# A change to a kernel

A Trainium2 kernel in raw Bass. Each change is traced through the code before it is run; then its result is given, and at the end why.

## The inputs

From the reference program:

~~~python
kernel_name = 'mk_lm_tower_d1_tok_ids768_r4_1a2ed3'
~~~

The reference program's inputs, by name, type and shape:

~~~text
x: int32 [16, 128]
mask_BS_i1_0: int32 [16, 128]
L0_tok_tok_table: float32 [8000, 192]
L0_tok_pos_table: float32 [128, 192]
L0_tok_type_table: float32 [2, 192]
L0_tok_gamma: float32 [192]
L0_tok_beta: float32 [192]
L0_attn_Wq: float32 [192, 192]
L0_attn_Wk: float32 [192, 192]
L0_attn_Wv: float32 [192, 192]
L0_attn_Wo: float32 [192, 192]
L0_ffn_phi: float32 [192, 64, 1]
L0_ffn_scale: float32 [1]
L0_ffn_w1: float32 [64, 192, 768]
L0_ffn_b1: float32 [64, 768]
L0_ffn_w2: float32 [64, 768, 192]
L0_ffn_b2: float32 [64, 192]
~~~

## The kernel

This version passes the check below. Parts that the changes do not touch are left out, as marked.

~~~python
from contextlib import ExitStack
import concourse.bass as bass
from concourse import mybir
F32 = mybir.dt.float32
I32 = mybir.dt.int32
U32 = mybir.dt.uint32
ACT = mybir.ActivationFunctionType
ALU = mybir.AluOpType
AX = mybir.AxisListType
P = 128
B, S = 16, 128
D = 192
HD = D // 2
H, FD = 12, 16
HH = H // 2
NE, F = 64, 768
NC, J = 8, 2
NPAIR = NE // 2
G = 8
NG = NE // G
GP = G // 2
KT1 = 2 * D // P
KT2 = F // P
SLOTS = 2 * GP
W1C = KT1 * F
W2C = 2 * KT2 * D
SLOT = W1C + W2C
LATE = 7620
TABLES = (8000, 128, 2)
MAGIC = float(0x5F3759DF)
PROJECT = ["XT'", "QK0'", "QK1'"]
ORDER = ["S0", "S1", "V", "PV0", "XN~", "YT0", "LT~", "PV1", "YN0", "XT'", "LN~", "WO0", "YT1", "QK0'", "DT~",
         "YN1", "XS~", "WO1", "QK1'", "CT~"]
def shared_uses(order):
    turns = [s for s in order if s[-1] in "'~V"]
    return {s: (n % 2, n // 2) for n, s in enumerate(turns)}, ((len(turns) + 1) // 2, len(turns) // 2)
def tower_kernel(nc, x, types, tok_table, pos_table, type_table, gamma, beta, wq, wk, wv, wo, phi, scale,
                 w1, b1, w2, b2, out):
    with ExitStack() as ctx:
        def sb(name, cols, parts=P):
            return ctx.enter_context(nc.sbuf_tensor(name, [parts, cols], F32))
        def sem(name):
            return ctx.enter_context(nc.semaphore(name))
        ring = sb("ring", SLOTS * SLOT)
        hidden = sb("hidden", B * D)[:, :].rearrange("p (b d) -> p b d", b=B)
# ... lines 46 to 50 left out
        late = sb("late", LATE)
        def carve(tensor, at, sizes):
            views = []
            for n in sizes:
                views.append(tensor[:, at:at + n])
                at += n
            return views, at
        (slot_out, h_sb, h_t, act_t, staged0, staged1, y_sb0, y_sb1), end = carve(
            late, 0, [B * D, F, F, F, KT1 * GP * 32, KT1 * GP * 32, D, D])
# ... lines 60 to 66 left out
        def w1_slot(k):
            return ring[:, k * SLOT:k * SLOT + W1C].rearrange("p (k f) -> p k f", k=KT1)
        def w2_slot(k):
            return ring[:, k * SLOT + W1C:(k + 1) * SLOT].rearrange("p (e t d) -> p e t d", e=2, t=KT2)
        EARLY_SLOT = 6
        (probs, q_diag, xa_t, q_t, k_t, xn_t, yn_t), end = carve(
            ring, EARLY_SLOT * SLOT + W1C, [2 * H * S, H * S, 2 * J * S, 2 * J * S, 2 * J * S, 2 * J * S, 2 * S])
        assert end <= SLOTS * SLOT, end
        (ids, phi_sq, phi_w, b1_sb), _ = carve(probs, 0, [6 * S, 2 * NE, 4 * NE, F])
        (emb, emb_sum, xa, v_aug, xn, yn, pv_sb, exp_d, log_t, disp, disp_t, log_c, exp_c, comb, w_qkv, w_o, mask,
         head_mask, phi_sb, phi_n, gam, bet, small, ones), end = carve(
            late, 0, [3 * J * D, J * D, J * D, J * H * 32, J * D, D, 3 * S, P, P, P, P, J * NE, J * NE, 2 * J * NE,
                      2 * 3 * D, 2 * D, S, HH, 2 * NE, 2 * NE, D, D, 166, HD])
        assert end <= LATE, end
        emb = emb.rearrange("p (t j d) -> p t j d", t=3, j=J)
        emb_sum = emb_sum.rearrange("p (j d) -> p j d", j=J)
        xa = xa.rearrange("p (j d) -> p j d", j=J)
        xa_t = xa_t.rearrange("p (c m) -> p c m", c=2)
# ... lines 85 to 88 left out
        probs = probs.rearrange("p (u h m) -> p u h m", u=2, h=H)
        xn = xn.rearrange("p (j d) -> p j d", j=J)
# ... lines 91 to 99 left out
        phi_sb, phi_sq = (a.rearrange("p (c n) -> p c n", c=2) for a in (phi_sb, phi_sq))
        psum = ctx.enter_context(nc.psum_tensor("psum", [P, 8, 512], F32))
        PV_BANK, Y_BANK, WO_BANK, SHARED_BANK = 3, 4, 5, 6
# ... lines 103 to 112 left out
        ids_ready = sem("ids_ready")
        ids_staged = sem("ids_staged")
        gathered = sem("gathered")
        emb_summed = sem("emb_summed")
        emb_normed = sem("emb_normed")
        scaled = sem("scaled")
        hidden_ready = sem("hidden_ready")
        xa_ready = sem("xa_ready")
# ... lines 121 to 128 left out
        diag_low = sem("diag_low")
        diag_high = sem("diag_high")
        scores_done = sem("scores_done")
        squared = sem("squared")
        masked = sem("masked")
        pv_done = sem("pv_done")
        pv_copied = sem("pv_copied")
        y_turned = sem("y_turned")
# ... lines 137 to 141 left out
        xn_ready = sem("xn_ready")
# ... lines 143 to 167 left out
        y_dram = nc.dram_tensor("slot_outputs", [NE * B, D], F32, kind="Internal").ap()
        def order_of(c):
            return PROJECT if c is None else [s for s in ORDER if runs(s, c)]
        def shared(stage, c):
            uses, _ = shared_uses(order_of(c))
            bank, before = uses[stage]
            if c is None or type(c) is int and c in (0, NC):
                bodies = {None: [], 0: [None], NC: [None, 0] + [1] * (NC - 2) + [NC - 1]}[c]
                return bank, before + sum(shared_uses(order_of(k))[1][bank] for k in bodies)
            start = sum(shared_uses(order_of(k))[1][bank] for k in (None, 0))
            each = shared_uses(order_of(1))[1][bank]
            return bank, c * each + (start - each + before)
        def runs_self(c):
            return type(c) is not int or c < NC
        def runs_next(c):
            return type(c) is not int or c < NC - 1
        def runs_embed(c):
            return type(c) is not int or c < NC - 2
        def runs_prev(c):
            return type(c) is not int or c > 0
        def couples(eng, body, peeled=2):
            body(0)
            with eng.Fori(1, NC - peeled) as c:
                body(c)
            for k in range(NC - peeled, NC - 1):
                body(k)
            body(NC - 1)
            body(NC)
        def runs(stage, c):
            if "'" in stage:
                return runs_next(c)
            return runs_prev(c) if "~" in stage else runs_self(c)
        def wait_free(eng, stage, c):
            bank, before = shared(stage, c)
            eng.wait_ge(shared_free[bank], before + 1)
        def diagonal(eng, c, j, g, ready):
            b = c * J + j
            if j == 0:
                eng.wait_ge(qk_copied, 2 * c + 1)
            if not first(b):
                eng.wait_ge(scores_done, 4 * b - 2 + 2 * g)
            eng.tensor_tensor(
                q_diag[0:HD, g], q_t[0:HD, g, j * S:(j + 1) * S].unsqueeze(1).to_broadcast([HD, HH, S]),
                head_mask[0:HD, :].unsqueeze(2).to_broadcast([HD, HH, S]), ALU.mult).then_inc(ready, 1)
        def first(i):
            return type(i) is int and i == 0
        def groups(eng, group):
            group(0, 0)
            group(0, 1)
            with eng.Fori(1, NG // 2) as i:
                group(i, 0)
                group(i, 1)
        def apart(eng):
            eng.sem_inc(waits_apart, 1)
        def turn(pe, to, of, rows):
            return pe.transpose(to, of, ident[0:rows, 0:rows])
        block = ctx.enter_context(nc.Block())
        @block.sync
        def _(sp):
            raw = ids.bitcast(I32)
            sp.dma_start(raw[0:B, 0:S], x).then_inc(ids_loaded, 16)
            sp.dma_start(raw[0:B, S:2 * S], types).then_inc(ids_loaded, 16)
            sp.dma_start(gam, gamma.rearrange("(o d) -> o d", o=1).to_broadcast([P, D])).then_inc(norm_loaded, 16)
            sp.dma_start(bet, beta.rearrange("(o d) -> o d", o=1).to_broadcast([P, D])).then_inc(norm_loaded, 16)
            sp.dma_start(phi_sb[0:HD], phi.rearrange("(c p) n o -> p c (n o)", c=2)).then_inc(phi_loaded, 16)
            sp.dma_start(phi_w[0:HD, 3 * NE:3 * NE + 1],
                         scale.rearrange("(o d) -> o d", o=1).to_broadcast([HD, 1])).then_inc(phi_loaded, 16)
            sp.dma_start(b1_sb[0:NE, :], b1).then_inc(b1_loaded, 16)
            for n, w in enumerate((wq, wk, wv)):
                sp.dma_start(w_qkv[0:HD, :, n * D:(n + 1) * D],
                             w.rearrange("(c p) n -> p c n", c=2)).then_inc(wqkv_loaded, 16)
            sp.dma_start(w_o, wo.rearrange("(c p) n -> p c n", c=2)).then_inc(wo_loaded, 16)
            w1_pairs = w1.rearrange("(n e) k f -> n (e k) f", e=2).rearrange("n (k p) f -> n p k f", p=P)
            w2_pairs = w2.rearrange("(n e) (p t) d -> n p e t d", e=2, t=KT2)
            def load_w1(slot, pair):
                sp.dma_start(w1_slot(slot), pair).then_inc(w1_loaded[slot], 16)
            def load_w2(slot, pair):
                sp.dma_start(w2_slot(slot), pair).then_inc(w2_loaded[slot], 16)
            for slot in range(EARLY_SLOT + 1):
                sp.wait_ge(gathered, 16 * 3 * J * min(slot + 3, NC))
                load_w1(slot, w1_pairs[slot])
                if slot < EARLY_SLOT:
                    load_w2(slot, w2_pairs[slot])
            wait_free(sp, "CT~", NC)
            load_w1(SLOTS - 1, w1_pairs[SLOTS - 1])
            for slot in range(EARLY_SLOT, SLOTS):
                load_w2(slot, w2_pairs[slot])
            sp.dma_start(slot_out[NE:P], b2.unsqueeze(1).to_broadcast([NE, B, D])).then_inc(b2_loaded, 16)
            with sp.Fori(1, NG // 2) as i:
                for u in range(2):
                    sp.wait_ge(w1_used, 2 * i + (u - 1))
                    for slot in range(GP * u, GP * (u + 1)):
                        load_w1(slot, w1_pairs[bass.ds(i * SLOTS + slot, 1)].squeeze(0))
                    sp.wait_ge(w2_used, 2 * i + (u - 1))
                    for slot in range(GP * u, GP * (u + 1)):
                        load_w2(slot, w2_pairs[bass.ds(i * SLOTS + slot, 1)].squeeze(0))
            for i in range(2):
                sp.wait_ge(y_stored[i], 16 * (NG // 2))
            sp.dma_start(slot_out[0:NE], y_dram.rearrange("(n b) d -> n b d", b=B)).then_inc(y_loaded, 16)
            for c in range(NC):
                sp.wait_ge(added, J * (c + 1))
                sp.dma_start(out[J * c:J * (c + 1)].rearrange("b m d -> m b d"),
                             hidden[:, J * c:J * (c + 1), :]).then_inc(out_stored, 16)
            sp.wait_ge(out_stored, 16 * NC)
        @block.gpsimd
        def _(pool):
            pool.memset(ident, 0.0).then_inc(zeroed, 1)
            pool.memset(mask, 1.0).then_inc(zeroed, 1)
            pool.memset(head_mask[0:HD, :], 1.0).then_inc(zeroed, 1)
            pool.memset(ones[0:HD, :], 1.0).then_inc(consts_ready, 1)
# ... lines 278 to 282 left out
            pool.affine_select(out=head_mask[0:HD, :], in_=head_mask[0:HD, :], compare_op=ALU.is_ge, fill=0.0,
                               base=0, pattern=[[-FD, HH]], channel_multiplier=1).then_inc(zeroed, 1)
            pool.wait_ge(zeroed, 4)
            pool.affine_select(out=head_mask[0:HD, :], in_=head_mask[0:HD, :], compare_op=ALU.is_ge, fill=0.0,
                               base=FD - 1, pattern=[[FD, HH]], channel_multiplier=-1).then_inc(consts_ready, 1)
            pool.iota(odd, pattern=[[0, 1]], base=0, channel_multiplier=1).then_inc(consts_ready, 1)
            pool.memset(v_aug[:, :, :, FD:32], 1.0).then_inc(consts_ready, 1)
            pool.memset(slots_t, 0.0).then_inc(consts_ready, 1)
            pool.wait_ge(norm_loaded, 32)
            pool.wait_ge(ids_ready, 1)
            id_all = small[:, 0:3 * B].bitcast(U32).rearrange("p (t b) -> p t b", t=3)
            id_couple = small[:, 48:48 + 3 * J].bitcast(U32).rearrange("p (t j) -> p t j", t=3)
            def gather(k):
                if not first(k):
                    pool.wait_ge(emb_summed, k)
                pool.tensor_copy(id_couple, id_all[:, :, bass.ds(k * J, J)]).then_inc(ids_staged, 1)
                pool.wait_ge(ids_staged, k + 1)
                apart(pool)
                for t, table in enumerate((tok_table, pos_table, type_table)):
                    for j in range(J):
                        pool.indirect_dma_start(
                            out=emb[:, t, j, :], out_offset=None, in_=table,
                            in_offset=bass.IndirectOffsetOnAxis(ap=id_couple[:, t, j:j + 1], axis=0),
                        ).then_inc(gathered, 16)
            def scale_shift(k):
                part = hidden[:, bass.ds(k * J, J), :]
                pool.wait_ge(emb_normed, k + 1)
                pool.tensor_tensor(part, part, gam.unsqueeze(1).to_broadcast([P, J, D]), ALU.mult)\
                    .then_inc(scaled, 1)
                pool.wait_ge(scaled, k + 1)
                apart(pool)
                pool.tensor_tensor(part, part, bet.unsqueeze(1).to_broadcast([P, J, D]), ALU.add)\
                    .then_inc(hidden_ready, 1)
            def body(c):
                if not runs_self(c):
                    return
                diagonal(pool, c, 1, 1, diag_high)
                if type(c) is not int or c < NC - 3:
                    gather(c + 3)
                if runs_embed(c):
                    scale_shift(c + 2)
                if runs_next(c):
                    diagonal(pool, c + 1, 0, 1, diag_high)
# ... lines 326 to 331 left out
            couples(pool, body, peeled=3)
            wait_free(pool, "XS~", NC)
            wait_free(pool, "CT~", NC)
            def stage(i, u):
                if not first(i):
                    pool.wait_ge(w1_used, 2 * i + (u - 1))
                pool.tensor_copy(staged[u], slots_t[:, :, bass.ds(i * SLOTS + GP * u, GP), :])\
                    .then_inc(slots_staged, 1)
            groups(pool, stage)
        @block.tensor
        def _(pe):
# ... lines 343 to 367 left out
            def scores(c, j):
                b = c * J + j
                if j == 0:
                    pe.wait_ge(qk_copied, 2 * (c + 1))
                for m, (bank, g, h0, n) in enumerate([(0, 0, 0, 4), (1, 0, 4, 2), (1, 1, 0, 2), (2, 1, 2, 4)]):
                    pe.wait_ge((diag_low, diag_high)[g], b + 1)
                    if not first(b) and m != 2:
                        pe.wait_ge(squared, 3 * b + (bank - 2))
                    at = {0: 0, 1: 0, 2: 2 * S, 3: 0}[m]
                    pe.matmul(psum[:, bank, at:at + n * S], k_t[0:HD, g, j * S:(j + 1) * S],
                              q_diag[0:HD, g, h0:h0 + n, :], start=True, stop=True,
                              skip_group_check=True).then_inc(scores_done, 1)
# ... lines 380 to 392 left out
            def turn_y(c, j):
                b = c * J + j
                pe.wait_ge(pv_copied, b + 1)
                if not first(b):
                    pe.wait_ge(yn_copied, b)
                for k in range(3):
                    mm = turn(pe, psum[:, Y_BANK, k * S:(k + 1) * S], pv_sb[:, k * S:(k + 1) * S], P)
                mm.then_inc(y_turned, 1)
            def turn_yn(c, j):
                pe.wait_ge(y_normed, c * J + (j + 1))
                for k in range(2):
                    mm = turn(pe, psum[0:HD, Y_BANK, k * S:(k + 1) * S], yn[:, k * HD:(k + 1) * HD], P)
                mm.then_inc(yn_turned, 1)
            def project_out(c, j):
                b = c * J + j
                pe.wait_ge(yn_copied, b + 1)
                if not first(b):
                    pe.wait_ge(attended, b)
                for k in range(2):
                    mm = pe.matmul(psum[:, WO_BANK, 0:D], yn_t[0:HD, k, :], w_o[:, k, :],
                                   start=(k == 0), stop=(k == 1))
                mm.then_inc(wo_done, 1)
# ... lines 415 to 452 left out
            def body(c):
                for stage in ORDER:
                    if not runs(stage, c):
                        continue
                    if "'" in stage or stage == "V":
                        project(stage, c)
                    elif "~" in stage:
                        route(stage, c)
                    else:
                        attend[stage[:-1]](c, int(stage[-1]))
# ... lines 463 to 482 left out
            def group(i, u):
                g = 2 * i + u
                pe.wait_ge(slots_staged, g + 1)
                for k in range(GP):
                    pe.wait_ge(w1_loaded[GP * u + k], 16 * (i + 1))
                for kt in range(KT1):
                    for half in range(2):
                        for k in range(GP):
                            mm = pe.matmul(psum[32 * k:32 * k + 32, half, 0:F // 2], staged[u][:, kt, k, :],
                                           w1_slot(GP * u + k)[:, kt, half * (F // 2):(half + 1) * (F // 2)],
                                           start=(kt == 0), stop=(kt == KT1 - 1), skip_group_check=True)
                mm.then_inc(w1_used, 1)
                pe.wait_ge(h_copied, 2 * g + 2)
                for t in range(KT2):
                    mm = turn(pe, psum[:, 2 + t // 4, (t % 4) * P:(t % 4 + 1) * P], h_sb[:, t, :], P)
                    if t in (3, KT2 - 1):
                        mm.then_inc(h_turned, 1)
                for k in range(GP):
                    pe.wait_ge(w2_loaded[GP * u + k], 16 * (i + 1))
                if u or not first(i):
                    pe.wait_ge(y_ready, g)
                for t in range(KT2):
                    if t in (0, 4):
                        pe.wait_ge(act_ready, 2 * g + (1 if t == 0 else 2))
                    for k in range(GP):
                        mm = pe.matmul(psum[32 * k:32 * k + 32, 4, 0:2 * D], act_t[:, t, 32 * k:32 * k + 32],
                                       w2_slot(GP * u + k)[:, :, t, :], start=(t == 0), stop=(t == KT2 - 1),
                                       skip_group_check=True)
                mm.then_inc(w2_used, 1)
# ... lines 512 to 518 left out
                          start=True, stop=True).then_inc(combined, 1)
        @block.vector
        def _(dve):
            BEFORE, BODY = 94, 32
            base, done = [0], [0]
            def tick(ins):
                done[0] += 1
                ins.then_inc(vec_step, 1)
            def settle():
                dve.wait_ge(vec_step, base[0] + done[0])
            def step(ins):
                tick(ins)
                settle()
            def rsqrt(y, v, t):
                step(dve.tensor_scalar(y.bitcast(I32), v.bitcast(I32), 1, None, ALU.logical_shift_right))
                step(dve.tensor_scalar(y.bitcast(I32), y.bitcast(I32), -1.0, MAGIC, ALU.mult, ALU.add))
                for _ in range(3):
                    step(dve.scalar_tensor_tensor(out=t, in0=v, scalar=-0.5, in1=y, op0=ALU.mult, op1=ALU.mult))
                    step(dve.tensor_tensor(t, t, y, ALU.mult))
                    step(dve.scalar_tensor_tensor(out=y, in0=t, scalar=1.5, in1=y, op0=ALU.add, op1=ALU.mult))
            EMB, ATT, ROU = 0, J, 2 * J
            stats = small[:, 60:96].rearrange("p (j s) -> p j s", s=6)
# ... lines 541 to 545 left out
            def statistics(e, a, r):
                def bn(at, rows):
                    for j in range(J):
                        ins = dve.bn_stats(stats[:, at + j, :], rows(j))
                    return ins
                def row(k):
                    return lambda j: hidden[:, bass.ds(k * J + j, 1), :]
                for k, done_rows in ((e, emb_normed), (a, xa_ready), (r, xn_ready)):
                    if k is not None and not first(k):
                        dve.wait_ge(done_rows, k)
                if e is not None:
                    dve.wait_ge(gathered, 16 * 3 * J * (e + 1))
                    tick(dve.tensor_tensor(emb_sum, emb[:, 0], emb[:, 1], ALU.add))
                if a is not None:
                    dve.wait_ge(hidden_ready, a + 1)
                    apart(dve)
                    ins = bn(ATT, row(a))
                if e is not None:
                    settle()
                    dve.tensor_tensor(emb_sum, emb_sum, emb[:, 2], ALU.add).then_inc(emb_summed, 1)
                if r is not None:
                    dve.wait_ge(attended, J * (r + 1))
                    apart(dve)
                    ins = bn(ROU, row(r))
                if e is not None:
                    dve.wait_ge(emb_summed, e + 1)
                    apart(dve)
                    ins = bn(EMB, lambda j: emb_sum[:, j, :])
                step(ins)
                apart(dve)
                for at, k in ((ATT, a), (ROU, r), (EMB, e)):
                    if k is not None:
                        for j in range(J):
                            ins = dve.bn_aggr(mv[:, at + j, :], stats[:, at + j, :])
                step(ins)
                if e is not None:
                    tick(dve.tensor_scalar(vs[:, EMB:EMB + J], mv[:, EMB:EMB + J, 1], 1e-12, None, ALU.add))
                if a is not None:
                    tick(dve.tensor_scalar(vs[:, ATT:ATT + J], mv[:, ATT:ATT + J, 1], 1e-5, None, ALU.add))
                if r is not None:
                    tick(dve.tensor_scalar(vs[:, ROU:ROU + J], mv[:, ROU:ROU + J, 1], 1e-5, None, ALU.add))
                    tick(dve.tensor_scalar(vs[:, ROU + J:], mv[:, ROU:ROU + J, 1], float(D), None, ALU.mult))
                settle()
            def normalise(e, a, r, here=None):
                def rows(k, out, source, at, scale_by, ready):
                    if k is None:
                        return
                    for j in range(J):
                        ins = dve.tensor_scalar(out(j), source(j), mv[:, at + j, 0:1], scale_by(j),
                                                ALU.subtract, ALU.mult)
                    ins.then_inc(ready, 1)
                rsqrt(rs, vs, tmp)
                if here is not None:
                    diagonal(dve, here, 1, 0, diag_low)
                length, rstd_r, inverse = tmp[:, 0:J], rs[:, ROU:ROU + J], tmp[:, J:2 * J]
                if r is not None:
                    tick(dve.tensor_tensor(length, vs[:, ROU + J:], rs[:, ROU + J:], ALU.mult))
                    settle()
                    step(dve.tensor_tensor(length, length, rstd_r, ALU.mult))
                    step(dve.tensor_scalar(length, length, 1e-12, None, ALU.max))
                    tick(dve.reciprocal(inverse, length))
                    settle()
                    step(dve.tensor_tensor(rstd_r, rstd_r, inverse, ALU.mult))
                rows(r, lambda j: xn[:, j:j + 1, :], lambda j: hidden[:, bass.ds(r * J + j, 1), :], ROU,
                     lambda j: rs[:, ROU + j:ROU + j + 1], xn_ready)
                if here is not None:
                    mask_scores(here, 0)
                rows(a, lambda j: xa[:, j:j + 1, :], lambda j: hidden[:, bass.ds(a * J + j, 1), :], ATT,
                     lambda j: rs[:, ATT + j:ATT + j + 1], xa_ready)
                rows(e, lambda j: hidden[:, bass.ds(e * J + j, 1), :], lambda j: emb_sum[:, j:j + 1, :], EMB,
                     lambda j: rs[:, EMB + j:EMB + j + 1], emb_normed)
            def mask_scores(c, j):
                b = c * J + j
                for k in range(3):
                    part = probs[:, j, 4 * k:4 * k + 4, :]
                    dve.wait_ge(squared, 3 * b + (k + 1))
                    dve.scalar_tensor_tensor(out=part, in0=part, scalar=1.0,
                                             in1=mask.unsqueeze(1).to_broadcast([P, 4, S]),
                                             op0=ALU.add, op1=ALU.mult).then_inc(masked, 1)
            def normalise_y(c, j):
                dve.wait_ge(y_turned, c * J + (j + 1))
                heads = psum[:, Y_BANK, 0:3 * S].rearrange("p (h e) -> p h e", e=32)
                step(dve.tensor_scalar(den_y, heads[:, :, FD], 2e-12, None, ALU.add))
                step(dve.reciprocal(rec_y, den_y))
                dve.tensor_tensor(yn.rearrange("p (h e) -> p h e", e=FD), heads[:, :, 0:FD],
                                  rec_y.unsqueeze(2).to_broadcast([P, H, FD]), ALU.mult).then_inc(y_normed, 1)
            def add_attention(c, j):
                b = c * J + j
                dve.wait_ge(wo_done, b + 1)
                row = hidden[:, bass.ds(b, 1), :]
                dve.tensor_tensor(row, row, psum[:, WO_BANK, 0:D].unsqueeze(1), ALU.add).then_inc(attended, 1)
            def dispatch_max(c):
                bank, before = shared("LT~", c)
                dve.wait_ge(shared_full[bank], before + 1)
                dve.tensor_reduce(max_d, psum[:, SHARED_BANK + bank, 0:S], AX.X, ALU.max, negate=True)\
                    .then_inc(max_d_ready, 1)
            def dispatch_norm(c):
                dve.wait_ge(exp_d_ready, c)
                step(dve.reciprocal(rec_d, den_d))
                dve.tensor_scalar(disp, exp_d, rec_d, None, ALU.mult).then_inc(disp_ready, 1)
            def combine_max(c):
                bank, before = shared("LN~", c)
                dve.wait_ge(shared_full[bank], before + 1)
                logits = psum[:, SHARED_BANK + bank, 0:P].rearrange("p (j n) -> p j n", j=J)
                step(dve.tensor_reduce(max_c, logits, AX.X, ALU.max))
                step(dve.tensor_tensor(log_c, logits, max_c.unsqueeze(2).to_broadcast([P, J, NE]), ALU.subtract))
                dve.sem_inc(shared_free[bank], 1)
                dve.sem_inc(log_c_ready, 1)
            def combine_norm(c):
                dve.wait_ge(exp_c_ready, c)
                step(dve.tensor_reduce(den_c, exp_c, AX.X, ALU.add))
                step(dve.reciprocal(rec_c, den_c))
                dve.tensor_tensor(comb, exp_c.unsqueeze(2).to_broadcast([P, J, 2, NE]),
                                  rec_c.unsqueeze(2).unsqueeze(3).to_broadcast([P, J, 2, NE]), ALU.mult)\
                    .then_inc(comb_ready, 1)
            def body(c):
# ... lines 662 to 666 left out
                if not runs_embed(c):
                    dve.wait_ge(emb_normed, NC)
                if not runs_next(c):
                    dve.wait_ge(xa_ready, NC)
                statistics(*those)
                normalise(*those, c if here else None)
                if here:
                    mask_scores(c, 1)
                if prev:
                    dispatch_max(c)
                if here:
# ... lines 678 to 680 left out
                    combine_max(c)
                if here:
                    add_attention(c, 0)
                    normalise_y(c, 1)
                if runs_next(c):
                    diagonal(dve, c + 1, 0, 0, diag_low)
                if prev:
# ... lines 688 to 690 left out
                if type(c) is not int:
                    assert done[0] == BODY, done[0]
                    base[0], done[0] = BEFORE + (NC - 3) * BODY, 0
            dve.memset(vs, 1.0).then_inc(vec_step, 1)
            done[0] += 1
            dve.wait_ge(ids_loaded, 32)
# ... lines 697 to 706 left out
            dve.wait_ge(ids_turned, 1)
            dve.tensor_copy(small[:, 0:3 * B].bitcast(U32), psum[:, Y_BANK, 0:3 * B]).then_inc(ids_ready, 1)
            dve.wait_ge(consts_ready, 7)
            step(dve.tensor_scalar(odd, odd, 4, 1, ALU.logical_shift_right, ALU.bitwise_and))
            dve.wait_ge(phi_loaded, 32)
            dve.tensor_tensor(phi_sq[0:HD], phi_sb[0:HD], phi_sb[0:HD], ALU.mult).then_inc(phi_squared, 1)
            dve.wait_ge(phi_summed, 1)
            n2, r, t = (phi_w[0:HD, i * NE:(i + 1) * NE] for i in range(3))
# ... lines 715 to 722 left out
            dve.wait_ge(b1_turned, 1)
            dve.tensor_copy(b1_t, psum[:, PV_BANK, 0:KT2 * NE].rearrange("p (t n) -> p t n", t=KT2))\
                .then_inc(b1_ready, 1)
            for k in range(2):
                statistics(k, None, None)
                normalise(k, None, None)
                if k == 0:
                    statistics(None, 0, None)
                    normalise(None, 0, None)
                    dve.wait_ge(xa_ready, 1)
            diagonal(dve, 0, 0, 0, diag_low)
            couples(dve, body)
            def group(i, u):
                g = 2 * i + u
                dve.wait_ge(w1_used, g + 1)
                dve.tensor_copy(h_sb[:, :, P // 2:P].rearrange("p t c -> p c t"),
                                psum[:, 1, 0:F // 2].rearrange("p (c t) -> p c t", t=KT2)).then_inc(h_copied, 1)
                for part, (t0, t1) in enumerate(((0, 4), (4, KT2))):
                    dve.wait_ge(h_turned, 2 * g + (part + 1))
                    dve.tensor_tensor(
                        h_t[:, t0:t1], psum[:, 2 + part, 0:(t1 - t0) * P].rearrange("p (t e b) -> p t e b", e=G, b=B),
                        b1_t[:, t0:t1, bass.ds(g * G, G)].unsqueeze(3).to_broadcast([P, t1 - t0, G, B]),
                        ALU.add).then_inc(bias_added, 1)
                dve.wait_ge(y_low, g + 1)
                apart(dve)
                dve.copy_predicated(y_sb[u], odd.to_broadcast([P, D]), psum[:, 4, D:2 * D]).then_inc(y_ready, 1)
            dve.wait_ge(slots_staged, 1)
            groups(dve, group)
# ... lines 751 to 755 left out
        def _(act):
            def evacuate(stage, c):
                if c is not None and not runs(stage, c):
                    return
                bank, before = shared(stage, c)
                full = psum[:, SHARED_BANK + bank, :]
                act.wait_ge(shared_full[bank], before + 1)
                if stage == "XT'":
                    ins = act.copy(xa_t[0:HD], full[0:HD, :].rearrange("p (h m) -> p h m", h=2))
                elif stage[:2] == "QK":
                    n = int(stage[2])
                    act.copy((q_t, k_t)[n][0:HD], full[0:HD, :].rearrange("p (h m) -> p h m", h=2))\
                        .then_inc(qk_copied, 1)
                    act.wait_ge(qk_copied, n + 1 if c is None else 2 * (c + 1) + (n + 1))
                    act.sem_inc(shared_free[bank], 1)
                    return
                elif stage == "V":
                    ins = act.copy(v_aug[:, :, :, 0:FD], full[:, 0:J * D].rearrange("p (j h e) -> p j h e", j=J, e=FD))
                elif stage == "XN~":
                    ins = act.copy(xn_t[0:HD], full[0:HD, :].rearrange("p (h m) -> p h m", h=2))
                elif stage == "DT~":
                    ins = act.copy(disp_t, full[:, 0:P].rearrange("p (j n) -> p j n", j=J))
                elif stage == "XS~":
                    part = full[:, 0:3 * J * NPAIR].rearrange("p (t j n) -> p t n j", t=3, j=J)
                    even, oddn = bass.ds(c * J - J, J), bass.ds(c * J + (B - J), J)
                    act.copy(slots_t[:, 0, :, even], part[:, 0])
                    act.copy(slots_t[:, 2, :, oddn], part[:, 1])
                    act.copy(slots_t[0:NE, 1, :, even], part[0:NE, 2])
                    ins = act.copy(slots_t[NE:P, 1, :, oddn], part[NE:P, 2])
                else:
                    ins = act.copy(combine_t[:, bass.ds(c * J - J, J), :],
                                   full[:, 0:J * S].rearrange("p (j m) -> p j m", j=J))
                ins.then_inc(shared_free[bank], 1)
            def square(c, j):
                b = c * J + j
                for k, ready in enumerate((1, 3, 4)):
                    act.wait_ge(scores_done, 4 * b + ready)
                    act.activation(probs[:, j, 4 * k:4 * k + 4, :],
                                   psum[:, k, :].rearrange("p (h m) -> p h m", h=4), ACT.Square,
                                   bias=1.0, scale=0.25).then_inc(squared, 1)
            def copy_pv(c, j):
                act.wait_ge(pv_done, c * J + (j + 1))
                act.copy(pv_sb, psum[:, PV_BANK, 0:3 * S]).then_inc(pv_copied, 1)
            def copy_yn(c, j):
                act.wait_ge(yn_turned, c * J + (j + 1))
                act.copy(yn_t[0:HD], psum[0:HD, Y_BANK, 0:2 * S].rearrange("p (c m) -> p c m", c=2))\
                    .then_inc(yn_copied, 1)
            def dispatch_exp(c):
                if not runs_prev(c):
                    return
                bank, before = shared("LT~", c)
                logits = psum[:, SHARED_BANK + bank, 0:S]
                act.wait_ge(max_d_ready, c)
                act.activation(exp_d, logits, ACT.Exp, bias=max_d, accum_out=den_d).then_inc(exp_d_ready, 1)
                act.copy(log_t, logits).then_inc(shared_free[bank], 1)
            def combine_exp(c):
                if runs_prev(c):
                    act.wait_ge(log_c_ready, c)
                    act.activation(exp_c, log_c, ACT.Exp).then_inc(exp_c_ready, 1)
            def body(c):
                here = runs_self(c)
                if here:
                    square(c, 0)
                    square(c, 1)
                    evacuate("V", c)
                    copy_pv(c, 0)
                evacuate("XN~", c)
                dispatch_exp(c)
# ... lines 824 to 827 left out
                combine_exp(c)
                evacuate("QK0'", c)
                evacuate("DT~", c)
                if here:
                    copy_yn(c, 1)
                evacuate("XS~", c)
                evacuate("QK1'", c)
                evacuate("CT~", c)
            max_d, den_d = small[:, 132:133], small[:, 133:134]
            act.wait_ge(consts_ready, 7)
# ... lines 838 to 840 left out
            def group(i, u):
                g = 2 * i + u
                act.wait_ge(w1_used, g + 1)
                act.copy(h_sb[:, :, 0:P // 2].rearrange("p t c -> p c t"),
                         psum[:, 0, 0:F // 2].rearrange("p (c t) -> p c t", t=KT2)).then_inc(h_copied, 1)
                for part, (t0, t1) in enumerate(((0, 4), (4, KT2))):
                    act.wait_ge(bias_added, 2 * g + (part + 1))
                    act.activation(act_t[:, t0:t1, :], h_t[:, t0:t1].rearrange("p t e b -> p t (e b)"), ACT.Gelu)\
                        .then_inc(act_ready, 1)
                act.wait_ge(w2_used, g + 1)
                if not first(i):
                    act.wait_ge(y_stored[u], 16 * i)
                act.copy(y_sb[u], psum[:, 4, 0:D]).then_inc(y_low, 1)
                act.wait_ge(y_ready, g + 1)
                act.dma_start(y_dram[bass.ds(g * P, P), :], y_sb[u]).then_inc(y_stored[u], 16)
            groups(act, group)
_INS = ['x', 'mask_BS_i1_0', 'L0_tok_tok_table', 'L0_tok_pos_table', 'L0_tok_type_table', 'L0_tok_gamma',
        'L0_tok_beta', 'L0_attn_Wq', 'L0_attn_Wk', 'L0_attn_Wv', 'L0_attn_Wo', 'L0_ffn_phi', 'L0_ffn_scale',
        'L0_ffn_w1', 'L0_ffn_b1', 'L0_ffn_w2', 'L0_ffn_b2']
_OUT = ((16, 128, 192), 'float32')
def kernel(**inputs):
# ... lines 862 to 867 left out
    for name in _INS:
        a = _np.ascontiguousarray(inputs[name])
        arrays[f"in_{name}_dram"] = a
        args.append(nc.dram_tensor(f"in_{name}_dram", a.shape, _mybir.dt.from_np(a.dtype), kind="ExternalInput").ap())
    shape, dtype = _OUT
    args.append(nc.dram_tensor("out_0_dram", shape, _mybir.dt.from_np(_np.dtype(dtype)), kind="ExternalOutput").ap())
# ... lines 874 to 877 left out
~~~

## The check

Each version is built for the chip and then run in the instruction-level simulator with its race detector on. The run must end, and the outputs must be finite and agree with the reference within bounds. A version can fail by a data race, a semaphore race, a deadlock, NaN or inf, wrong values, a read of memory that it has not written, or a refusal by the build. The simulator fills memory that was never written with NaN and refuses most reads of bytes that still belong to an earlier tile.

## Change 1, to the kernel above

~~~diff
--- before.py
+++ after.py
@@ -29,8 +29,8 @@
 TABLES = (8000, 128, 2)
 MAGIC = float(0x5F3759DF)
 PROJECT = ["XT'", "QK0'", "QK1'"]
-ORDER = ["S0", "S1", "V", "PV0", "XN~", "YT0", "LT~", "PV1", "YN0", "XT'", "LN~", "WO0", "YT1", "QK0'", "DT~",
-         "YN1", "XS~", "WO1", "QK1'", "CT~"]
+ORDER = ["S0", "V", "S1", "PV0", "YT0", "XN~", "LT~", "PV1", "YN0", "XT'", "LN~", "WO0", "YT1", "QK0'", "DT~",
+         "QK1'", "YN1", "XS~", "WO1", "CT~"]
 def shared_uses(order):
     turns = [s for s in order if s[-1] in "'~V"]
     return {s: (n % 2, n // 2) for n, s in enumerate(turns)}, ((len(turns) + 1) // 2, len(turns) // 2)
@@ -72,13 +72,14 @@
         (probs, q_diag, xa_t, q_t, k_t, xn_t, yn_t), end = carve(
             ring, EARLY_SLOT * SLOT + W1C, [2 * H * S, H * S, 2 * J * S, 2 * J * S, 2 * J * S, 2 * J * S, 2 * S])
         assert end <= SLOTS * SLOT, end
-        (ids, phi_sq, phi_w, b1_sb), _ = carve(probs, 0, [6 * S, 2 * NE, 4 * NE, F])
+        (ids, phi_sq, phi_w, b1_sb, emb_second), end = carve(probs, 0, [6 * S, 2 * NE, 4 * NE, F, 3 * J * D])
+        assert end <= 2 * H * S
         (emb, emb_sum, xa, v_aug, xn, yn, pv_sb, exp_d, log_t, disp, disp_t, log_c, exp_c, comb, w_qkv, w_o, mask,
          head_mask, phi_sb, phi_n, gam, bet, small, ones), end = carve(
             late, 0, [3 * J * D, J * D, J * D, J * H * 32, J * D, D, 3 * S, P, P, P, P, J * NE, J * NE, 2 * J * NE,
                       2 * 3 * D, 2 * D, S, HH, 2 * NE, 2 * NE, D, D, 166, HD])
         assert end <= LATE, end
-        emb = emb.rearrange("p (t j d) -> p t j d", t=3, j=J)
+        emb, emb_second = (a.rearrange("p (t j d) -> p t j d", t=3, j=J) for a in (emb, emb_second))
         emb_sum = emb_sum.rearrange("p (j d) -> p j d", j=J)
         xa = xa.rearrange("p (j d) -> p j d", j=J)
         xa_t = xa_t.rearrange("p (c m) -> p c m", c=2)
@@ -248,10 +249,12 @@
                 load_w1(slot, w1_pairs[slot])
                 if slot < EARLY_SLOT:
                     load_w2(slot, w2_pairs[slot])
+            sp.wait_ge(pv_done, B)
+            load_w1(SLOTS - 1, w1_pairs[SLOTS - 1])
+            load_w2(EARLY_SLOT, w2_pairs[EARLY_SLOT])
+            wait_free(sp, "LT~", NC)
+            load_w2(SLOTS - 1, w2_pairs[SLOTS - 1])
             wait_free(sp, "CT~", NC)
-            load_w1(SLOTS - 1, w1_pairs[SLOTS - 1])
-            for slot in range(EARLY_SLOT, SLOTS):
-                load_w2(slot, w2_pairs[slot])
             sp.dma_start(slot_out[NE:P], b2.unsqueeze(1).to_broadcast([NE, B, D])).then_inc(b2_loaded, 16)
             with sp.Fori(1, NG // 2) as i:
                 for u in range(2):
@@ -293,16 +296,21 @@
             id_all = small[:, 0:3 * B].bitcast(U32).rearrange("p (t b) -> p t b", t=3)
             id_couple = small[:, 48:48 + 3 * J].bitcast(U32).rearrange("p (t j) -> p t j", t=3)
             def gather(k):
-                if not first(k):
-                    pool.wait_ge(emb_summed, k)
-                pool.tensor_copy(id_couple, id_all[:, :, bass.ds(k * J, J)]).then_inc(ids_staged, 1)
-                pool.wait_ge(ids_staged, k + 1)
+                rows = emb_second if type(k) is int and k == 1 else emb
+                if type(k) is not int or k > 1:
+                    pool.wait_ge(emb_summed, 1 if type(k) is int and k == 2 else k)
+                if type(k) is int:
+                    index = id_all[:, :, k * J:(k + 1) * J]
+                else:
+                    index = id_couple
+                    pool.tensor_copy(id_couple, id_all[:, :, bass.ds(k * J, J)]).then_inc(ids_staged, 1)
+                    pool.wait_ge(ids_staged, k - 3)
                 apart(pool)
                 for t, table in enumerate((tok_table, pos_table, type_table)):
                     for j in range(J):
                         pool.indirect_dma_start(
-                            out=emb[:, t, j, :], out_offset=None, in_=table,
-                            in_offset=bass.IndirectOffsetOnAxis(ap=id_couple[:, t, j:j + 1], axis=0),
+                            out=rows[:, t, j, :], out_offset=None, in_=table,
+                            in_offset=bass.IndirectOffsetOnAxis(ap=index[:, t, j:j + 1], axis=0),
                         ).then_inc(gathered, 16)
             def scale_shift(k):
                 part = hidden[:, bass.ds(k * J, J), :]
@@ -519,7 +527,7 @@
                           start=True, stop=True).then_inc(combined, 1)
         @block.vector
         def _(dve):
-            BEFORE, BODY = 94, 32
+            BEFORE, BODY = 81, 32
             base, done = [0], [0]
             def tick(ins):
                 done[0] += 1
@@ -529,12 +537,18 @@
             def step(ins):
                 tick(ins)
                 settle()
-            def rsqrt(y, v, t):
-                step(dve.tensor_scalar(y.bitcast(I32), v.bitcast(I32), 1, None, ALU.logical_shift_right))
+            def rsqrt(y, v, t, batch=None):
+                tick(dve.tensor_scalar(y.bitcast(I32), v.bitcast(I32), 1, None, ALU.logical_shift_right))
+                if batch is not None:
+                    diagonal(dve, batch[0], batch[1] + 1, 0, diag_low)
+                settle()
                 step(dve.tensor_scalar(y.bitcast(I32), y.bitcast(I32), -1.0, MAGIC, ALU.mult, ALU.add))
-                for _ in range(3):
+                for k in range(3):
                     step(dve.scalar_tensor_tensor(out=t, in0=v, scalar=-0.5, in1=y, op0=ALU.mult, op1=ALU.mult))
-                    step(dve.tensor_tensor(t, t, y, ALU.mult))
+                    tick(dve.tensor_tensor(t, t, y, ALU.mult))
+                    if batch is not None:
+                        mask_scores(batch[0], batch[1], k)
+                    settle()
                     step(dve.scalar_tensor_tensor(out=y, in0=t, scalar=1.5, in1=y, op0=ALU.add, op1=ALU.mult))
             EMB, ATT, ROU = 0, J, 2 * J
             stats = small[:, 60:96].rearrange("p (j s) -> p j s", s=6)
@@ -555,14 +569,15 @@
                         dve.wait_ge(done_rows, k)
                 if e is not None:
                     dve.wait_ge(gathered, 16 * 3 * J * (e + 1))
-                    tick(dve.tensor_tensor(emb_sum, emb[:, 0], emb[:, 1], ALU.add))
+                    rows3 = emb_second if type(e) is int and e == 1 else emb
+                    tick(dve.tensor_tensor(emb_sum, rows3[:, 0], rows3[:, 1], ALU.add))
                 if a is not None:
                     dve.wait_ge(hidden_ready, a + 1)
                     apart(dve)
                     ins = bn(ATT, row(a))
                 if e is not None:
                     settle()
-                    dve.tensor_tensor(emb_sum, emb_sum, emb[:, 2], ALU.add).then_inc(emb_summed, 1)
+                    dve.tensor_tensor(emb_sum, emb_sum, rows3[:, 2], ALU.add).then_inc(emb_summed, 1)
                 if r is not None:
                     dve.wait_ge(attended, J * (r + 1))
                     apart(dve)
@@ -587,46 +602,54 @@
                     tick(dve.tensor_scalar(vs[:, ROU + J:], mv[:, ROU:ROU + J, 1], float(D), None, ALU.mult))
                 settle()
             def normalise(e, a, r, here=None):
-                def rows(k, out, source, at, scale_by, ready):
-                    if k is None:
-                        return
-                    for j in range(J):
-                        ins = dve.tensor_scalar(out(j), source(j), mv[:, at + j, 0:1], scale_by(j),
-                                                ALU.subtract, ALU.mult)
-                    ins.then_inc(ready, 1)
-                rsqrt(rs, vs, tmp)
-                if here is not None:
-                    diagonal(dve, here, 1, 0, diag_low)
+                def centre(k, out, source, at, j):
+                    return dve.tensor_scalar(out, source, mv[:, at + j, 0:1], rs[:, at + j:at + j + 1],
+                                             ALU.subtract, ALU.mult)
+                def attention_row(j):
+                    if a is not None:
+                        ins = centre(a, xa[:, j:j + 1, :], hidden[:, bass.ds(a * J + j, 1), :], ATT, j)
+                        if j == J - 1:
+                            ins.then_inc(xa_ready, 1)
+                def embedded_row(j):
+                    if e is not None:
+                        ins = centre(e, hidden[:, bass.ds(e * J + j, 1), :], emb_sum[:, j:j + 1, :], EMB, j)
+                        if j == J - 1:
+                            ins.then_inc(emb_normed, 1)
+                rsqrt(rs, vs, tmp, None if here is None else (here, 0))
+                if r is None:
+                    for row in (attention_row, embedded_row):
+                        for j in range(J):
+                            row(j)
+                    return
                 length, rstd_r, inverse = tmp[:, 0:J], rs[:, ROU:ROU + J], tmp[:, J:2 * J]
-                if r is not None:
-                    tick(dve.tensor_tensor(length, vs[:, ROU + J:], rs[:, ROU + J:], ALU.mult))
-                    settle()
-                    step(dve.tensor_tensor(length, length, rstd_r, ALU.mult))
-                    step(dve.tensor_scalar(length, length, 1e-12, None, ALU.max))
-                    tick(dve.reciprocal(inverse, length))
-                    settle()
-                    step(dve.tensor_tensor(rstd_r, rstd_r, inverse, ALU.mult))
-                rows(r, lambda j: xn[:, j:j + 1, :], lambda j: hidden[:, bass.ds(r * J + j, 1), :], ROU,
-                     lambda j: rs[:, ROU + j:ROU + j + 1], xn_ready)
-                if here is not None:
-                    mask_scores(here, 0)
-                rows(a, lambda j: xa[:, j:j + 1, :], lambda j: hidden[:, bass.ds(a * J + j, 1), :], ATT,
-                     lambda j: rs[:, ATT + j:ATT + j + 1], xa_ready)
-                rows(e, lambda j: hidden[:, bass.ds(e * J + j, 1), :], lambda j: emb_sum[:, j:j + 1, :], EMB,
-                     lambda j: rs[:, EMB + j:EMB + j + 1], emb_normed)
-            def mask_scores(c, j):
-                b = c * J + j
-                for k in range(3):
-                    part = probs[:, j, 4 * k:4 * k + 4, :]
-                    dve.wait_ge(squared, 3 * b + (k + 1))
-                    dve.scalar_tensor_tensor(out=part, in0=part, scalar=1.0,
-                                             in1=mask.unsqueeze(1).to_broadcast([P, 4, S]),
-                                             op0=ALU.add, op1=ALU.mult).then_inc(masked, 1)
+                tick(dve.tensor_tensor(length, vs[:, ROU + J:], rs[:, ROU + J:], ALU.mult))
+                attention_row(0)
+                settle()
+                tick(dve.tensor_tensor(length, length, rstd_r, ALU.mult))
+                attention_row(1)
+                settle()
+                tick(dve.tensor_scalar(length, length, 1e-12, None, ALU.max))
+                embedded_row(0)
+                settle()
+                tick(dve.reciprocal(inverse, length))
+                embedded_row(1)
+                settle()
+                step(dve.tensor_tensor(rstd_r, rstd_r, inverse, ALU.mult))
+                for j in range(J):
+                    ins = centre(r, xn[:, j:j + 1, :], hidden[:, bass.ds(r * J + j, 1), :], ROU, j)
+                ins.then_inc(xn_ready, 1)
+            def mask_scores(c, j, k):
+                part = probs[:, j, 4 * k:4 * k + 4, :]
+                dve.wait_ge(squared, 3 * (c * J + j) + (k + 1))
+                dve.scalar_tensor_tensor(out=part, in0=part, scalar=1.0, in1=mask.unsqueeze(1).to_broadcast([P, 4, S]),
+                                         op0=ALU.add, op1=ALU.mult).then_inc(masked, 1)
+            heads = psum[:, Y_BANK, 0:3 * S].rearrange("p (h e) -> p h e", e=32)
+            def invert_y(c, j):
+                dve.wait_ge(y_turned, c * J + (j + 1))
+                step(dve.tensor_scalar(den_y, heads[:, :, FD], 2e-12, None, ALU.add))
+                tick(dve.reciprocal(rec_y, den_y))
             def normalise_y(c, j):
-                dve.wait_ge(y_turned, c * J + (j + 1))
-                heads = psum[:, Y_BANK, 0:3 * S].rearrange("p (h e) -> p h e", e=32)
-                step(dve.tensor_scalar(den_y, heads[:, :, FD], 2e-12, None, ALU.add))
-                step(dve.reciprocal(rec_y, den_y))
+                settle()
                 dve.tensor_tensor(yn.rearrange("p (h e) -> p h e", e=FD), heads[:, :, 0:FD],
                                   rec_y.unsqueeze(2).to_broadcast([P, H, FD]), ALU.mult).then_inc(y_normed, 1)
             def add_attention(c, j):
@@ -669,9 +692,13 @@
                 if not runs_next(c):
                     dve.wait_ge(xa_ready, NC)
                 statistics(*those)
+                if first(c):
+                    diagonal(dve, 0, 0, 0, diag_low)
                 normalise(*those, c if here else None)
                 if here:
-                    mask_scores(c, 1)
+                    for k in range(3):
+                        mask_scores(c, 1, k)
+                    invert_y(c, 0)
                 if prev:
                     dispatch_max(c)
                 if here:
@@ -681,6 +708,7 @@
                     combine_max(c)
                 if here:
                     add_attention(c, 0)
+                    invert_y(c, 1)
                     normalise_y(c, 1)
                 if runs_next(c):
                     diagonal(dve, c + 1, 0, 0, diag_low)
@@ -723,14 +751,10 @@
             dve.wait_ge(b1_turned, 1)
             dve.tensor_copy(b1_t, psum[:, PV_BANK, 0:KT2 * NE].rearrange("p (t n) -> p t n", t=KT2))\
                 .then_inc(b1_ready, 1)
-            for k in range(2):
-                statistics(k, None, None)
-                normalise(k, None, None)
-                if k == 0:
-                    statistics(None, 0, None)
-                    normalise(None, 0, None)
-                    dve.wait_ge(xa_ready, 1)
-            diagonal(dve, 0, 0, 0, diag_low)
+            statistics(0, None, None)
+            normalise(0, None, None)
+            statistics(1, 0, None)
+            normalise(1, 0, None)
             couples(dve, body)
             def group(i, u):
                 g = 2 * i + u
@@ -816,8 +840,10 @@
                 here = runs_self(c)
                 if here:
                     square(c, 0)
+                    evacuate("V", c)
+                    if first(c):
+                        act.wait_ge(emb_summed, 2)
                     square(c, 1)
-                    evacuate("V", c)
                     copy_pv(c, 0)
                 evacuate("XN~", c)
                 dispatch_exp(c)
@@ -828,10 +854,10 @@
                 combine_exp(c)
                 evacuate("QK0'", c)
                 evacuate("DT~", c)
+                evacuate("QK1'", c)
                 if here:
                     copy_yn(c, 1)
                 evacuate("XS~", c)
-                evacuate("QK1'", c)
                 evacuate("CT~", c)
             max_d, den_d = small[:, 132:133], small[:, 133:134]
             act.wait_ge(consts_ready, 7)
~~~

### Trace

1. The diff, in order.
- ORDER: V moves ahead of S1, XN~ behind YT0, QK1' ahead of YN1. This touches the `shared` bank and count arithmetic.
- carve of `probs`: adds `emb_second`, 1152 columns, and an assert.
- sync: w1 of slot 7 and w2 of slot 6 now follow `pv_done >= B`. w2 of slot 7 follows "LT~" of NC.
- gather: k == 1 lands in `emb_second`; the `emb_summed` waits change; integer k uses `id_all` directly; the `ids_staged` count is k - 3.
- vector: BEFORE becomes 81. `rsqrt` hosts a diagonal and three masks; `statistics` reads `emb_second` for e == 1; `normalise` interleaves its rows; `invert_y` is split off; the first diagonal moves into body 0; the preamble becomes two rounds.
- scalar: V is evacuated before `square(c, 1)`, a wait on `emb_summed` is added, and QK1' is evacuated earlier.

2. Shared banks under the new ORDER, middle trip: V 0, XN~ 1, LT~ 0, XT' 1, LN~ 0, QK0' 1, DT~ 0, QK1' 1, XS~ 0, CT~ 1. Five uses fall on each bank, as before. For c = 0 the order is V 0, XT' 1, QK0' 0, QK1' 1. For c = NC it is XN~ 0, LT~ 1, LN~ 0, DT~ 1, XS~ 0, CT~ 1. `shared` derives all counts from the same list. Does the scalar queue follow PE order? PE has S0, V, S1, PV0, YT0, XN~, and ACT has `square(c, 0)`, V, `square(c, 1)`, `copy_pv(c, 0)`, XN~. Later both have DT~, QK1', YN1, XS~. The printed orders match; `project` and `route` are partly left out.

3. Space of `emb_second`: 6*128 + 128 + 256 + 768 = 1920, and 1920 + 1152 = 3072 = 2*H*S. The assert holds with equality. The columns are 1920..3071, all inside probs u = 1 (1536..3071). Can `square(0, 1)` overwrite rows not yet summed? ACT has `act.wait_ge(emb_summed, 2)` ahead of it, and the second increment comes from the add that last reads `rows3[:, 2]`. `square(0, 0)` writes only 0..1535. This closes.

4. Early weight loads. SLOT = 4608 and W1C = 2304. The scratch starts at w2 of slot 6: probs 0..3071, q_diag 3072..4607, then xa_t, q_t, k_t, xn_t and yn_t at 4608..6911. So w2 of slot 6 and w1 of slot 7 cover exactly probs and q_diag. `pv_done` reaches B = 16 after the last PV, which follows the last masks, squares and scores. No further diagonal is written after that, since `runs_next(7)` is false. w2 of slot 7 covers the five transposed buffers. Does LN~ still read xn_t after LT~ is freed? The free rides on `act.copy(log_t, logits)`, and LN~ fills `0:P`, which fits a transpose of `log_t`; the `route` lines are left out, so no fault is shown. yn_t's last reader WO1 of c = 7 precedes LT~ of NC on PE, whose matmuls complete in program order.

5. Counts on `vec_step`. Old preamble rounds: 15 + 14 + 15 = 44. New: `statistics(0)` 4 + rsqrt 11 = 15, and `statistics(1, 0)` 5 + 11 = 16, total 31. The difference of 13 turns 94 into 81. In a middle body, `normalise` with r still has five ticks and the two y inversions still have two each, so BODY = 32 stands.

6. Vector deadlock question: in `rsqrt`, `diagonal(dve, c, 1, 0)` waits `scores_done >= 8c + 2`. Those are the first two S0 matmuls, which of the diagonals need only the group 0 one of b = 2c. For c = 0 that diagonal is issued after `statistics`, before `normalise`. The masks wait for squares of S0, which ACT issues first. `invert_y(c, 0)` waits for YT0, which PE reaches before XN~ and LT~, and its PV0 needs masks already issued. No cycle appears.

7. Buffer reuse in `normalise`: `attention_row` writes xa for a = c + 1 after the masks of (c, 0), whose scores follow QK and XT' of the old xa. Removing `dve.wait_ge(xa_ready, 1)` is covered by the `done_rows` loop in `statistics(2, 1, None)`, which waits `xa_ready >= 1` and `emb_normed >= 2`. `normalise_y` begins with `settle()`, so `rec_y` is complete.

8. Gather indices: loop trips c = 1..4 give k = 4..7, so `ids_staged` waits for 1..4, matching one increment per trip. Integer k = 0..3 uses `id_all`, ready after `ids_ready`. gather(2) reuses `emb` after `emb_summed >= 1`, after round 0 was summed. The data ranges are ordered.

9. What does the `gathered` count mean now? Formerly gather(1) waited `emb_summed >= 1`, and that add follows `dve.wait_ge(gathered, 16 * 3 * J * (e + 1))`, i.e. 96 for e = 0. So no DMA of round 1 was in flight while the wait for 96 was open. Now the guard is `if type(k) is not int or k > 1`, so gather(1) has no wait on round 0 at all, only on `ids_ready`. Its six DMAs use the same semaphore `gathered`, 16 each.

10. Can round 1 increments meet the wait for 96? Take round 0 with five DMAs landed (80) and the sixth pending: one DMA of round 1 landing makes 96. The vector engine then adds `emb[:, 0]` and `emb[:, 1]` with a part not landed. The Trainium skill, in DMA: Bandwidth & Descriptors, warns of exactly this: two DMAs in flight on one semaphore let a later one's early completions fill the count. It also says completion is not ordered by sharing a queue, so one gpsimd queue does not close the question.

11. Is there another order between the rounds? The pool preamble (lines 326 to 331) is partly left out; a `scale_shift(0)` before gather(1) would order them through `emb_normed`. The dedicated buffer `emb_second` has no purpose unless round 1 flies beside round 0. The same shape recurs: gather(2) waits only `emb_summed >= 1`, so it can be in flight with gather(1) while the vector engine waits for 192. From gather(3) on, `emb_summed >= k` restores one round at a time.

12. Weighing. Bank counts, aliases, tick totals and early loads close on printed lines. The open fault is `gathered`: different increments can meet the waits for 96 and 192. If the simulator completes one queue's gathers strictly in order, it could stay hidden and the version would pass. The forecast is a semaphore race on `gathered`, at the first embedding rounds, before any output is formed.

Verdict before the run: it fails with a semaphore race (chance of passing: 36 in 100).

### Result

The version failed with a semaphore race.

~~~text
SemaphoreRace: DVE (I-1436) waits for semaphore $112 gathered >= 96, which can be met by Pool (I-211) (incremented it to 16), Pool (I-214) (incremented it to 32), Pool (I-217) (incremented it to 48), Pool (I-220) (incremented it to 64), Pool (I-223) (incremented it to 80), Pool (I-226) (incremented it to 96) and also by Pool (I-230) (incremented it to 112), Pool (I-233) (incremented it to 128), Pool (I-236) (incremented it to 144), Pool (I-239) (incremented it to 160), Pool (I-242) (incremented it to 176), Pool (I-245) (incremented it to 192): on hardware the wait may pass after either.
~~~

## Trying a fix

Steps 9 and 10 found it: the DVE wait for `gathered` >= 96 is round 0's, I-211 to I-226 are its six DMAs, and I-230 to I-245 are round 1's. Step 11's wait for 192 has the same slip. Round 1 needs its own semaphore, with later counts one round lower.

~~~diff
--- before.py
+++ after.py
@@ -115,4 +115,5 @@
         ids_staged = sem("ids_staged")
         gathered = sem("gathered")
+        gathered_second = sem("gathered_second")
         emb_summed = sem("emb_summed")
         emb_normed = sem("emb_normed")
@@ -246,5 +247,5 @@
                 sp.dma_start(w2_slot(slot), pair).then_inc(w2_loaded[slot], 16)
             for slot in range(EARLY_SLOT + 1):
-                sp.wait_ge(gathered, 16 * 3 * J * min(slot + 3, NC))
+                sp.wait_ge(gathered, 16 * 3 * J * (min(slot + 3, NC) - 1))
                 load_w1(slot, w1_pairs[slot])
                 if slot < EARLY_SLOT:
@@ -297,5 +298,6 @@
             id_couple = small[:, 48:48 + 3 * J].bitcast(U32).rearrange("p (t j) -> p t j", t=3)
             def gather(k):
-                rows = emb_second if type(k) is int and k == 1 else emb
+                second = type(k) is int and k == 1
+                rows, landed = (emb_second, gathered_second) if second else (emb, gathered)
                 if type(k) is not int or k > 1:
                     pool.wait_ge(emb_summed, 1 if type(k) is int and k == 2 else k)
@@ -312,5 +314,5 @@
                             out=rows[:, t, j, :], out_offset=None, in_=table,
                             in_offset=bass.IndirectOffsetOnAxis(ap=index[:, t, j:j + 1], axis=0),
-                        ).then_inc(gathered, 16)
+                        ).then_inc(landed, 16)
             def scale_shift(k):
                 part = hidden[:, bass.ds(k * J, J), :]
@@ -569,6 +571,10 @@
                         dve.wait_ge(done_rows, k)
                 if e is not None:
-                    dve.wait_ge(gathered, 16 * 3 * J * (e + 1))
-                    rows3 = emb_second if type(e) is int and e == 1 else emb
+                    if type(e) is int and e == 1:
+                        rows3 = emb_second
+                        dve.wait_ge(gathered_second, 16 * 3 * J)
+                    else:
+                        rows3 = emb
+                        dve.wait_ge(gathered, 16 * 3 * J * (1 if first(e) else e))
                     tick(dve.tensor_tensor(emb_sum, rows3[:, 0], rows3[:, 1], ALU.add))
                 if a is not None:
~~~

Round 1 alone raises `gathered_second` to 96. On `gathered`, round 2 starts only after `emb_summed` >= 1, which follows the wait for 96, and each later round starts after the previous sum. The total becomes 672, so the `sp` waits run from 192 to 672. The risk is a left-out wait on the old total, or a second fault in the early loads or the reordered stages; neither shows in the printed lines, so a pass is likely. Chance of passing: 83 in 100.

The patched version passed the check.

The run confirms the repair; the patched version was not run on a chip. The patch cures the fault: `landed` gives round 1 its own semaphore, and its gathers can still be in flight beside round 0's and round 2's, so no overlap and no part of the change is given up. The lowered `sp` thresholds were not tested alone. The left-out wait on the old total that the forecast feared did not block the run.

## Why change 1 failed

The rule comes from the message and from DMA: Bandwidth & Descriptors in the Trainium skill: DMAs that can be in flight together need separate semaphores where a wait is meant for only some of them. Before the change, gather(1) waited `emb_summed` >= 1, an increment that follows the wait for 96, so its DMAs could not count towards it. The fault is one that a chip could meet: the skill page reports stale data read after a wait on such a shared semaphore. Here the vector engine could sum embedding rows of round 0 before they have landed; this version was not run on a chip.

The trace in hindsight. The forecast was right. Step 9 decided it, with the missing wait and the 96, and step 10 the alternative count of five plus one.

One sentence of step 12 is false: "If the simulator completes one queue's gathers strictly in order, it could stay hidden". The message lists the increments in rising order, 16 to 192, and still reports the race.

Step 11 rested on left-out pool lines; the message settles that nothing there orders the two rounds. Its second case, gather(2) beside gather(1) at the wait for 192, is not in the message. The patched version lacks it: there 192 on `gathered` counts rounds 0 and 2, and gather(3) waits `emb_summed` >= 3.

To carry over. When a change double-buffers DMA loads by dropping the wait between two rounds, check whether both rounds still increment one semaphore: a wait for the first round's total can then be met by the second round's increments.
